# Causal attention with decay window, projection and LoRA feed-forward block

A Trainium2 kernel in raw Bass, and a series of changes to it. Each change is traced through the code, then its result is given.

The input x has 4096 rows of 256 columns, so there are 32 row tiles of 128 and 16 heads; a first stage normalises x and writes queries, keys and values, with queries and keys split into bf16 parts. Attention walks units (tile i, head h): the tensor engine scores 1024-key chunks into three two-bank slots of `s_ps`, the vector engine reduces them to `negmax`, the scalar engine exponentiates, and the tensor engine transposes the last five 128-key blocks two units later and multiplies them with values staged by GpSimd. Tiles 0 to 7 have one chunk per head, 8 to 15 two, 16 to 23 three and 24 to 31 four. A fast pass takes the maximum over the last 640 keys only; if a row sum exceeds `SUM_LIMIT`, `redo` selects a full pass with a maximum per chunk. Counting semaphores order the engines: `head_ready` and `older_ready` for scores, `max_ready`, `exp_done` in running chunk order, `job_ready` and `job_out` for transposes, and `group_done` and `group_out` for value groups.

## The inputs

The reference program's inputs, by name, type and shape:

~~~text
L0_attn_x: float32 [1, 4096, 256]
L0_attn_W_attn: float32 [256, 768]
L0_attn_W_proj: float32 [256, 256]
L0_ffn_W: float32 [256, 256]
L0_ffn_b: float32 [256]
L0_ffn_lora_down: float32 [4, 100]
L0_ffn_lora_up: float32 [50, 4]
L0_ffn_down_aux: float32 [100, 256]
L0_ffn_up_aux: float32 [256, 50]
L0_c: float32 [1, 256]
L0_wmod: float32 [256, 1536]
~~~

## The kernel

This version passes the check below. Parts that the changes do not touch are left out, as marked.

~~~python
import concourse.bass as bass
from concourse import mybir
from contextlib import ExitStack
def kernel_body(nc, x, w_attn, w_proj, ffn_wT, ffn_b, lora_downT, lora_upT, down_aux, up_auxT,
                            cond_cols, w_mod, ident_in, causal_in, decay_cols, out):
    fp32 = mybir.dt.float32
    bf16 = mybir.dt.bfloat16
    ALU = mybir.AluOpType
    ACT = mybir.ActivationFunctionType
    AX_X = mybir.AxisListType.X
    P = 128
    T, C = x.shape
    CH = C // P
    NT = T // P
    NH, HD = 16, 16
    PARTS = 3
    PAIRS = [(0, 0), (0, 1), (0, 2), (1, 0), (1, 1), (2, 0)]
    SROWS = len(PAIRS) * HD
    G = 4
    GT = G * P
    NG = NT // G
    EPS = 1e-5
    BANK = 512
    CW = 2 * BANK
    RING = 3
    WIN = 5
    VR = 8
    SCORE_SCALE = -0.25
    SUM_LIMIT = 1e37
    def chunks(i):
        return -(-(i + 1) * P // CW)
    def chunk_keys(i, c):
        n = (i + 1) * P
        return max(0, n - CW * (c + 1)), n - CW * c
    def blocks(i):
        return min(WIN, i + 1)
    def jobs(i):
        nb = blocks(i)
        return [(0, min(3, nb))] + ([(3, nb)] if nb > 3 else [])
    NCMAX = chunks(NT - 1)
    first_multi = min(i for i in range(NT) if chunks(i) > 1)
    chunk_base = [0]
    for i in range(NT):
        chunk_base.append(chunk_base[-1] + NH * chunks(i))
    older_base = [0]
    for i in range(NT):
        older_base.append(older_base[-1] + NH * (chunks(i) - 1))
    jobs_base = [0]
    for i in range(NT):
        jobs_base.append(jobs_base[-1] + len(jobs(i)) * NH)
    class Unit:
        def __init__(self, i, q, s):
            self.i, self.q, self.s = i, q, s
            self.h = q * 3 + s
            self.nc = chunks(i)
            self.buf = (i * NH + s) % RING
            self.jobs = jobs(i)
        def chunk(self, c):
            return self.h * self.nc + (chunk_base[self.i] + c)
        def units(self):
            return self.h + self.i * NH
        def older(self, c):
            return self.h * (self.nc - 1) + (older_base[self.i] + c - 1)
        def place(self, c):
            if self.nc <= 2:
                return (self.i * NH + self.s - c) % RING
            return 0 if c == 0 else 1 + (c - 1) % 2
        def place_free(self, c):
            prev = self.back(1)
            if self.nc == 1:
                n = self.chunk(0) - (RING - 1)
                return None if isinstance(n, int) and n <= 0 else n
            if self.nc == 2:
                return prev.chunk(0) + c
            if c == 0:
                return prev.chunk(0) + 1
            if c <= 2:
                last = max(range(1, prev.nc), key=lambda k: (prev.nc > 2 and k % 2 == c % 2, k))
                return prev.chunk(last) + 1
            return self.chunk(c - 2) + 1
        def slot(self):
            return (self.s - 1) % 3
        def groups_before_reuse(self):
            if isinstance(self.h, int) and self.h < 2:
                return self.i * GROUPS
            return self.q + (self.i * GROUPS + 1 + (self.s - 1) // 3)
        def groups_issued(self):
            if isinstance(self.h, int) and self.h < 2:
                return self.i * GROUPS + self.h
            return self.q + (self.i * GROUPS + (self.s + 2) // 3)
        def all_jobs(self):
            return self.h * len(self.jobs) + jobs_base[self.i]
        def back(self, lag):
            if isinstance(self.q, int):
                h = self.h - lag
                i = self.i
                if h < 0:
                    h, i = h + NH, i - 1
                return Unit(i, h // 3, h % 3) if i >= 0 else None
            s = self.s - lag
            return Unit(self.i, self.q + s // 3, s % 3)
    PEEL = 4
    def tile_units(eng, i, body):
        for h in range(PEEL):
            body(Unit(i, h // 3, h % 3), h)
        with eng.Fori(0, (NH - PEEL) // 3) as k:
            for r in range(3):
                s = PEEL + r
                body(Unit(i, k + s // 3, s % 3), None)
    TLAG = 2
    GROUPS = 1 + (NH - 1) // 3
# ... lines 112 to 119 left out
    parts_d = nc.dram_tensor("parts_d", [PARTS, 2, C, T], bf16, kind="Internal").ap()
    v_d = nc.dram_tensor("v_d", [T, C], fp32, kind="Internal").ap()
    y_d = nc.dram_tensor("y_d", [T, C], fp32, kind="Internal").ap()
# ... lines 123 to 127 left out
    with ctx:
        def sb(name, shape, dt, scope=ctx):
            return scope.enter_context(nc.sbuf_tensor(name, shape, dt))
        def sem(name):
            return ctx.enter_context(nc.semaphore(name))
# ... lines 133 to 166 left out
        with s1:
# ... lines 168 to 200 left out
            pt_ps = s1.enter_context(nc.psum_tensor("pt_ps", [P, CH, GT], fp32))
            kq_ps = s1.enter_context(nc.psum_tensor("kq_ps", [P, 4, GT], fp32))
            v_ps = s1.enter_context(nc.psum_tensor("v_ps", [P, G, C], fp32))
            w_ps = kq_ps
            KQ_OFF = [C, C + P, 0, P]
            SHIFT_A, SCALE_A, SHIFT_B, SCALE_B = range(4)
            MOD_OF = [0, 1, 3, 4]
# ... lines 208 to 212 left out
            def _(sp):
                for dst, src in ((cnd[:], cond_cols), (wmod_t, w_mod.rearrange("(h p) n -> p h n", p=P)),
                                 (wa, wa_d), (ident[:], ident_in)):
                    sp.dma_start(dst, src).then_inc(w_loaded, 16)
                def load_x(g, b):
                    sp.dma_start(xs[:, b], x_tiles[:, bass.ds(g * G, G), :]).then_inc(x_loaded[b], 16)
                load_x(0, 0)
                load_x(1, 1)
                for dst, src in ((wp_g[:], w_proj.rearrange("(h p) n -> p h n", p=P)),
                                 (wf_g[:], ffn_wT.rearrange("(h p) n -> p h n", p=P)),
                                 (ld_t[:], lora_downT), (lu_t[:], lora_upT), (da_t[:], down_aux),
                                 (ua_t[:], up_auxT), (b_row[:], ffn_b), (causal[:], causal_in)):
                    sp.dma_start(dst, src).then_inc(aux_loaded, 16)
                def body(g, b, k, first, last):
                    tok = bass.ds(g * GT, GT)
                    if last >= 2:
                        sp.wait_ge(xn_ready, g + 1)
                        load_x(g + 2, b)
                    for n, ready in ((0, high_ready), (None, v_out), (1, mid_ready), (2, low_ready)):
                        sp.wait_ge(ready, g + 1)
                        if n is None:
                            sp.dma_start(v_tiles[:, bass.ds(g * G, G), :], v_sb).then_inc(v_stored[b], 16)
                            continue
                        for kq in range(2):
                            sp.dma_start(parts_d[n, kq].rearrange("(m p) t -> p m t", p=P)[:, :, tok],
                                         part[n][:, 2 * kq:2 * kq + 2, :]).then_inc(parts_stored[b], 16)
                    sp.wait_ge(parts_stored[b], (k + 1) * 96)
                    for j, (_, kp) in enumerate(PAIRS):
                        sp.dma_start(k_stack[HD * j:HD * (j + 1), :, tok],
                                     parts_d[kp, 0, :, tok].rearrange("(h d) t -> d h t", d=HD)).then_inc(k_loaded, 16)
                for g in range(NG):
                    body(g, g % 2, g // 2, min(g, 2), min(NG - 1 - g, 2))
                sp.wait_ge(k_loaded, 16 * len(PAIRS) * NG)
                for b in range(2):
                    sp.wait_ge(v_stored[b], 16 * (NG // 2))
# ... lines 248 to 262 left out
                def body(g, b, k, first, last):
                    if first >= 2:
                        act.wait_ge(low_ready, g - 1)
                    elif first == 0:
                        act.wait_ge(v_step, V_DONE)
                    for m in range(4):
                        act.wait_ge(kq_ready, g * 4 + (m + 1))
                        nc.scalar.activation(kq32[:, b, m, :], kq_ps[:, m, :], ACT.Identity, bias=kq_bias[:, m:m + 1]
                                             ).then_inc(kq_out, 1)
                    if last >= 1:
                        if first >= 1:
                            act.wait_ge(v_ready, g)
                        half_hT(g + 1, 1 - b)
                    if first >= 1:
                        act.wait_ge(parts_stored[1 - b], (k + b) * 96)
                    act.wait_ge(kq_out, g * 4 + 4)
                    nc.scalar.copy(part[0][:], kq32[:, b]).then_inc(high_ready, 1)
                    if last >= 2:
                        std(g + 2, b)
                    act.wait_ge(rest1_ready, g + 1)
                    nc.scalar.copy(part[1][:], kq32[:, b]).then_inc(mid_ready, 1)
                paired(act, NG, body)
            @block.gpsimd
            def _(pool):
                def body(g, b, k, first, last):
                    pool.wait_ge(mid_ready, g + 1)
                    nc.gpsimd.tensor_tensor(part[2][:], kq32[:, b], part[1][:], ALU.subtract).then_inc(low_ready, 1)
                paired(pool, NG, body)
            steps = [0]
            @block.vector
            def _(dve):
                def step(ins):
                    steps[0] += 1
                    ins.then_inc(v_step, 1)
                    return steps[0]
                def serial(ins):
                    dve.wait_ge(v_step, step(ins))
# ... lines 300 to 314 left out
                for a, v in ((0, SHIFT_A), (1, SHIFT_B)):
                    for cc in range(CH):
                        n = step(nc.vector.tensor_scalar(sh_bc[:, a, cc, :], ones_t[:], mod_c[:, v, cc:cc + 1], None, ALU.mult))
                assert n == V_SH
                for v in (SCALE_A, SCALE_B):
                    serial(nc.vector.tensor_scalar_add(mod_c[:, v, :], mod_c[:, v, :], 1.0))
                dve.wait_ge(pe_step, PE_BIAS)
                for cc in range(CH):
                    step(nc.vector.tensor_scalar(wa_f[:, cc, 0:C], wa[:, cc, 0:C], mod_c[:, SCALE_A, cc:cc + 1],
                                                 SCORE_SCALE, ALU.mult, ALU.mult))
                    step(nc.vector.tensor_scalar(wa_f[:, cc, C:3 * C], wa[:, cc, C:3 * C],
                                                 mod_c[:, SCALE_A, cc:cc + 1], None, ALU.mult))
                step(nc.vector.tensor_copy(kq_bias[:, 0:2], w_ps[:, 2, 0:2]))
                step(nc.vector.tensor_scalar(kq_bias[:, 2:4], w_ps[:, 2, 2:4], SCORE_SCALE, None, ALU.mult))
                serial(nc.vector.tensor_copy(v_bias[:], w_ps[:, 1, 0:C]))
                assert steps[0] == V_BIAS
                serial(nc.vector.tensor_scalar(s2, g2, 0.0, 2.0, ALU.is_ge, ALU.mult))
                serial(nc.vector.tensor_scalar_add(s2, s2, -1.0))
                serial(nc.vector.tensor_tensor(g2, g2, s2, ALU.mult))
                serial(nc.vector.scalar_tensor_tensor(g2, g2, 0.25, s2, ALU.max, ALU.mult))
                dve.wait_ge(pe_step, PE_A2)
                assert step(nc.vector.tensor_copy(a2_t[:], w_ps[0:4, 3, 0:C])) == V_A2
# ... lines 337 to 380 left out
                def body(g, b, k, first, last):
                    if last >= 1:
                        dve.wait_ge(xnT_ready, g + 1)
                        dve.wait_ge(stats_ready, g + 2)
                        normalise(g + 1, 1 - b)
                    if last >= 2:
                        stats(g + 2, b, k + 1)
                    if last >= 1:
                        if first >= 1:
                            dve.wait_ge(v_ready, g)
                        if last >= 2:
                            dve.wait_ge(stat6_done, g + 3)
                        half_hT(g + 1, 1 - b)
                    if last >= 2:
                        means(g + 2, b)
                    dve.wait_ge(high_ready, g + 1)
                    nc.vector.tensor_tensor(kq32[:, b], kq32[:, b], part[0][:], ALU.subtract).then_inc(rest1_ready, 1)
                    dve.wait_ge(v_ready, g + 1)
                    if first >= 1:
                        dve.wait_ge(v_stored[1 - b], (k + b) * 16)
                    nc.vector.tensor_tensor(v_sb, v_ps[:], v_bias[:].unsqueeze(1).to_broadcast([P, G, C]),
                                            ALU.add).then_inc(v_out, 1)
# ... lines 403 to 448 left out
                def body(g, b, k, first, last):
                    pe.wait_ge(hT_by_act, g + 1)
                    pe.wait_ge(hT_by_dve, g + 1)
                    for m in range(4):
                        if first >= 1:
                            pe.wait_ge(kq_out, g * 4 + (m - 3))
                        for cc in range(CH):
                            mm = nc.tensor.matmul(kq_ps[:, m, :], wa_f[:, cc, KQ_OFF[m]:KQ_OFF[m] + P], hT[b][:, cc, :],
                                                  start=(cc == 0), stop=(cc == CH - 1))
                        mm.then_inc(kq_ready, 1)
                    if last >= 1:
                        transposes(g + 1)
                    if first >= 1:
                        pe.wait_ge(v_out, g)
                    for t in range(G):
                        for cc in range(CH):
                            mm = nc.tensor.matmul(v_ps[:, t, :], hT[b][:, cc, P * t:P * (t + 1)], wa_f[:, cc, 2 * C:3 * C],
                                                  start=(cc == 0), stop=(cc == CH - 1))
                    mm.then_inc(v_ready, 1)
                paired(pe, NG, body)
        redo = sb("redo", [1, 1], mybir.dt.int32)
        def attention(full):
            tag = "full_" if full else "fast_"
            s2 = ExitStack()
            q_loaded = [sem(tag + f"q_loaded{b}") for b in range(2)]
# ... lines 474 to 479 left out
            job_ready = sem(tag + "job_ready")
            job_out = sem(tag + "job_out")
            staged = sem(tag + "staged")
            group_done = sem(tag + "group_done")
            group_out = sem(tag + "group_out")
            back_ready = sem(tag + "back_ready")
            spread_ready = sem(tag + "spread_ready")
# ... lines 487 to 491 left out
            worst_ready = sem(tag + "worst_ready")
            worst_steps = 2 + 3 * NT
            with s2:
                q_stack = sb(tag + "q_stack", [SROWS, 2, NH, 2 * P], bf16, s2)
                probs = sb(tag + "probs", [P, RING, CW], fp32, s2)
                probsT = sb(tag + "probsT", [P, RING, WIN, P], fp32, s2)
                vals = sb(tag + "vals", [P, VR, C], fp32, s2)
                dec_c = sb(tag + "dec_c", [P, WIN, P], fp32, s2)
                worst = sb(tag + "worst", [P, NH], fp32, s2)
                worst_row = sb(tag + "worst_row", [P, 1], fp32, s2)
                TC = 32
                vstage0 = sb(tag + "vstage0", [P, WIN, 1, TC], fp32, s2)
                vstage = sb(tag + "vstage", [P, WIN, 3, TC], fp32, s2)
                yT_sb = sb(tag + "yT_sb", [3 * TC, GROUPS, P], fp32, s2)
                y_sb = sb(tag + "y_sb", [P, 2, C], fp32, s2)
                negmax = sb(tag + "negmax", [P, 2, NH, NCMAX], fp32, s2)
                sums = sb(tag + "sums", [P, 2, NH, NCMAX], fp32, s2)
                negtop = sb(tag + "negtop", [P, NH], fp32, s2)
                spread = sb(tag + "spread", [P, NH, NCMAX], fp32, s2)
                weight = sb(tag + "weight", [P, NH, NCMAX], fp32, s2)
                scaled = sb(tag + "scaled", [P, NH, NCMAX], fp32, s2)
                total = sb(tag + "total", [P, NH], fp32, s2)
                factor = sb(tag + "factor", [P, NH], fp32, s2)
                s_ps = s2.enter_context(nc.psum_tensor(tag + "s_ps", [P, RING, CW], fp32))
                t_ps = s2.enter_context(nc.psum_tensor(tag + "t_ps", [P, 2, BANK], fp32))
# ... lines 517 to 519 left out
                def _(sp):
                    sp.dma_start(dec_c[:], decay_cols).then_inc(decay_loaded, 16)
                    def store_y(i):
                        sp.wait_ge(y_out, i + 1)
                        sp.dma_start(y_tiles[:, i, :], y_sb[:, i % 2, :]).then_inc(y_stored[i % 2], 16)
                    for m in range(NT // 2):
                        if m >= 2:
                            sp.wait_ge(head_ready, NH * (2 * m - 2))
                            if older_base[2 * m - 2] > 0:
                                sp.wait_ge(older_ready, older_base[2 * m - 2])
                        for j, (qp, _) in enumerate(PAIRS):
                            sp.dma_start(q_stack[HD * j:HD * (j + 1), m % 2, :, :],
                                         parts_d[qp, 1, :, 2 * P * m:2 * P * (m + 1)].rearrange("(h d) t -> d h t", d=HD)
                                         ).then_inc(q_loaded[m % 2], 16)
                        if m >= VR // 2:
                            sp.wait_ge(staged, GROUPS * (2 * m - VR + WIN + 1))
                        sp.dma_start(vals[:, (2 * m) % VR:(2 * m) % VR + 2, :], v_tiles[:, 2 * m:2 * m + 2, :]
                                     ).then_inc(vals_loaded[m % 2], 16)
                        for i in (2 * m - 4, 2 * m - 3):
                            if i >= 0:
                                store_y(i)
                    for i in range(NT - 4, NT):
                        store_y(i)
                    for b in range(2):
                        sp.wait_ge(y_stored[b], 16 * (NT // 2))
                def score_chunk(pe, u, c):
                    k0, k1 = chunk_keys(u.i, c)
                    b = u.place(c)
                    need = u.place_free(c)
                    if need is not None:
                        pe.wait_ge(exp_done, need)
                    q = q_stack[:, (u.i // 2) % 2, u.h, P * (u.i % 2):P * (u.i % 2 + 1)]
                    for o in range(0, k1 - k0, BANK):
                        n = min(BANK, k1 - k0 - o)
                        diag = c == 0 and k0 + o + n == k1
                        last = nc.tensor.matmul(s_ps[:, b, o:o + n], q, k_stack[:, u.h, k0 + o:k0 + o + n],
                                                start=True, stop=not diag)
                        if diag:
                            last = nc.tensor.matmul(s_ps[:, b, o + n - P:o + n], ident_b[:], causal[:], start=False, stop=True)
                    last.then_inc(head_ready if c == 0 else older_ready, 1)
                def transpose_job(pe, u, j):
                    if j == 0:
                        pe.wait_ge(exp_done, u.chunk(0) + 1)
                    prev = u.back(1)
                    if prev is not None and j < len(prev.jobs):
                        pe.wait_ge(job_out, prev.all_jobs() + (j + 1))
                    if j == 0 and isinstance(u.h, int) and u.h == 1 and u.i > 0:
                        pe.wait_ge(y_out, u.i)
                    if j == 1:
                        pe.wait_ge(group_out, u.groups_issued())
                    w0 = min(CW, (u.i + 1) * P)
                    b0, b1 = u.jobs[j]
                    for b in range(b0, b1):
                        lo = w0 - P * (blocks(u.i) - b)
                        last = nc.tensor.transpose(t_ps[:, j, P * (b - b0):P * (b - b0 + 1)], probs[:, u.buf, lo:lo + P], ident[:])
                    last.then_inc(job_ready, 1)
                def group_heads(u):
                    return [u] if isinstance(u.h, int) and u.h == 0 else [u.back(2), u.back(1), u]
                def values_group(pe, u, b0=0, b1=WIN):
                    n = u.q + u.i * GROUPS
                    if b0 == 0:
                        after = Unit(u.i, u.q, u.s + 1)
                        pe.wait_ge(job_out, after.all_jobs())
                        pe.wait_ge(staged, n + 1)
                        if not (isinstance(n, int) and n == 0):
                            pe.wait_ge(group_out, n)
                    heads = group_heads(u)
                    vs = vstage0 if len(heads) == 1 else vstage
                    nb = blocks(u.i)
                    for b in range(b0, min(b1, nb)):
                        for j, v in enumerate(heads):
                            last = nc.tensor.matmul(g_ps[TC * j:TC * (j + 1), 0:P], vs[:, b, j, :],
                                                    probsT[:, v.slot(), b, :], start=(b == 0), stop=(b == nb - 1))
                    if b1 >= nb:
                        last.then_inc(group_done, 1)
                def turn_back(pe, i):
                    last_t = Unit(i + 1, 0, 0) if i + 1 < NT else Unit(i, (NH - 1) // 3, (NH - 1) % 3)
                    pe.wait_ge(job_out, last_t.all_jobs() + 1)
                    pe.wait_ge(group_out, GROUPS * (i + 1))
                    for g in range(GROUPS):
                        w = TC if g == 0 else 3 * TC
                        o = 0 if g == 0 else TC + 3 * TC * (g - 1)
                        last = nc.tensor.transpose(t_ps[:, 0, o:o + w], yT_sb[0:w, g, :], ident[0:w, 0:w])
                    last.then_inc(back_ready, 1)
                @block.tensor
                def _(pe):
                    def body(u, peeled):
                        t = u.back(TLAG)
                        if peeled == 0 and u.i % 2 == 0:
                            pe.wait_ge(q_loaded[(u.i // 2) % 2], 96 * (u.i // 4 + 1))
                        prev = u.back(1)
                        older = list(range(1, prev.nc)) if prev is not None else []
                        for c in older[0:2]:
                            score_chunk(pe, prev, c)
                        if peeled == 2 and u.i > 0:
                            group = Unit(u.i - 1, (NH - 1) // 3, 0)
                        elif peeled == 3:
                            group = Unit(u.i, 0, 0)
                        else:
                            group = u.back(3) if peeled is None and u.s == 0 else None
                        SPLIT = 2
                        early = group is not None and prev.nc > 2 and blocks(group.i) > SPLIT and peeled != 3
                        if early:
                            values_group(pe, group, 0, SPLIT)
                        score_chunk(pe, u, 0)
                        if early:
                            for c in older[2:]:
                                score_chunk(pe, prev, c)
                            values_group(pe, group, SPLIT)
                        if peeled == 3 and u.i > 0:
                            turn_back(pe, u.i - 1)
                        if group is not None and not early:
                            values_group(pe, group)
                        if t is not None:
                            transpose_job(pe, t, 0)
                        if not early:
                            for c in older[2:]:
                                score_chunk(pe, prev, c)
                        if t is not None and len(t.jobs) > 1:
                            transpose_job(pe, t, 1)
                    for i in range(NT):
                        tile_units(pe, i, body)
                    for c in range(1, NCMAX):
                        score_chunk(pe, Unit(NT - 1, (NH - 1) // 3, (NH - 1) % 3), c)
                    for h in (NH - 2, NH - 1):
                        for j in range(2):
                            transpose_job(pe, Unit(NT - 1, h // 3, h % 3), j)
                    values_group(pe, Unit(NT - 1, (NH - 1) // 3, 0))
                    turn_back(pe, NT - 1)
                    if not full:
                        pe.wait_ge(t_step, worst_steps)
                        nc.tensor.transpose(t_ps[0:1, 1, 0:P], worst_row[:], ident[:]).then_inc(worst_ready, 1)
                @block.scalar
                def _(act):
                    def exponential(u, c):
                        k0, k1 = chunk_keys(u.i, c)
                        b = u.place(c)
                        if full:
                            act.wait_ge(max_ready, u.chunk(c) + 1)
                        elif c == 0:
                            act.wait_ge(max_ready, u.units() + 1)
                        else:
                            act.wait_ge(older_ready, u.older(c) + 1)
                        par = u.i % 2
                        cm = c if full else 0
                        dst = src = s_ps[:, b, 0:k1 - k0]
                        if c == 0:
                            old = u.back(RING)
                            if old is not None:
                                act.wait_ge(job_ready, old.all_jobs() + len(old.jobs))
                            dst = probs[:, u.buf, 0:k1 - k0]
                        nc.scalar.activation(dst, src, ACT.Exp, bias=negmax[:, par, u.h, cm:cm + 1], scale=-1.0,
                                             accum_out=sums[:, par, u.h, c:c + 1]).then_inc(exp_done, 1)
                    def weights(i):
                        act.wait_ge(spread_ready, i + 1 - first_multi)
                        n = chunks(i)
                        nc.scalar.activation(weight[:, :, 0:n], spread[:, :, 0:n], ACT.Exp).then_inc(weight_ready, 1)
                    def body(u, peeled):
                        for c in range(u.nc):
                            exponential(u, c)
                        if full and peeled == 0 and u.i > 0 and chunks(u.i - 1) > 1:
                            weights(u.i - 1)
                    for i in range(NT):
                        tile_units(act, i, body)
                    if full:
                        weights(NT - 1)
                @block.gpsimd
                def _(pool):
                    nc.gpsimd.memset(vstage0[:], 0.0).then_inc(zeroed, 1)
                    nc.gpsimd.memset(vstage[:], 0.0).then_inc(zeroed, 1)
                    pool.wait_ge(zeroed, 2)
                    def stage(i, q, heads):
                        nb = blocks(i)
                        kt = i + 1 - nb
                        vs, h = (vstage0, 0) if heads == 1 else (vstage, q * 3 + 1)
                        done = 0
                        while done < nb:
                            r = (kt + done) % VR
                            n = min(nb - done, VR - r)
                            src = vals[:, r:r + n, bass.ds(h * HD, heads * HD)].rearrange("p b (j d) -> p b j d", d=HD)
                            last = nc.gpsimd.tensor_copy(vs[:, done:done + n, :, 0:HD], src)
                            done += n
                        last.then_inc(staged, 1)
                    def last_group(i):
                        pool.wait_ge(group_done, GROUPS * i + GROUPS - 1)
                        stage(i, GROUPS - 2, 3)
                    def body(u, peeled):
                        if peeled == 0 and u.i > 0:
                            last_group(u.i - 1)
                        if peeled == 1:
                            if u.i % 2 == 0:
                                pool.wait_ge(vals_loaded[(u.i // 2) % 2], 16 * (u.i // 4 + 1))
                            stage(u.i, 0, 1)
                        if peeled is None and u.s == 1:
                            k = u.q - 1
                            pool.wait_ge(group_done, k + (GROUPS * u.i + 1))
                            stage(u.i, k, 3)
                    for i in range(NT):
                        tile_units(pool, i, body)
                    last_group(NT - 1)
                tsteps = [0]
                @block.vector
                def _(dve):
                    dve.wait_ge(decay_loaded, 16)
                    def serial(ins):
                        tsteps[0] += 1
                        ins.then_inc(t_step, 1)
                        dve.wait_ge(t_step, tsteps[0])
                    def evacuate(u, j):
                        if u is None or j >= len(u.jobs):
                            return
                        if j == 0:
                            need = u.groups_before_reuse()
                            if not isinstance(need, int) or need > 0:
                                dve.wait_ge(group_done, need)
                        dve.wait_ge(job_ready, u.all_jobs() + (j + 1))
                        b0, b1 = u.jobs[j]
                        src = t_ps[:, j, 0:P * (b1 - b0)].rearrange("p (b q) -> p b q", q=P)
                        d0 = WIN - blocks(u.i) + b0
                        nc.vector.tensor_tensor(probsT[:, u.slot(), b0:b1, :], src, dec_c[:, d0:d0 + b1 - b0, :],
                                                ALU.mult).then_inc(job_out, 1)
                    def maximum(u, c):
                        k0, k1 = chunk_keys(u.i, c)
                        b = u.place(c)
                        if c == 0:
                            dve.wait_ge(head_ready, u.units() + 1)
                        else:
                            dve.wait_ge(older_ready, u.older(c) + 1)
                        lo = 0 if full else max(0, k1 - k0 - P * WIN)
                        nc.vector.tensor_reduce(out=negmax[:, u.i % 2, u.h, c:c + 1], in_=s_ps[:, b, lo:k1 - k0],
                                                axis=AX_X, op=ALU.min).then_inc(max_ready, 1)
                    if not full:
                        serial(nc.vector.memset(worst[:], 0.0))
                    def spreads(i):
                        n = chunks(i)
                        dve.wait_ge(max_ready, chunk_base[i + 1])
                        if i > first_multi:
                            dve.wait_ge(weight_ready, i - first_multi)
                        serial(nc.vector.tensor_reduce(out=negtop[:], in_=negmax[:, i % 2, :, 0:n], axis=AX_X, op=ALU.min))
                        nc.vector.tensor_tensor(spread[:, :, 0:n], negtop[:].unsqueeze(2).to_broadcast([P, NH, n]),
                                                negmax[:, i % 2, :, 0:n], ALU.subtract).then_inc(spread_ready, 1)
                    def factors(i):
                        n = chunks(i)
                        dve.wait_ge(exp_done, chunk_base[i + 1])
                        if not full:
                            serial(nc.vector.reduce_sum(total[:], sums[:, i % 2, :, 0:n], axis=AX_X))
                            serial(nc.vector.tensor_tensor(worst[:], worst[:], total[:], ALU.max))
                            serial(nc.vector.reciprocal(factor[:], total[:]))
                            return
# ... lines 769 to 781 left out
                                                t_ps[:, 0, :].rearrange("p (h w) -> p h w", w=TC)[:, :, 0:HD],
                                                factor[:].unsqueeze(2).to_broadcast([P, NH, HD]), ALU.mult).then_inc(y_out, 1)
                    def group_to_sb(u):
                        n = u.q + u.i * GROUPS
                        dve.wait_ge(group_done, n + 1)
                        if u.i > 0 and isinstance(u.h, int) and u.h == 0:
                            dve.wait_ge(back_ready, u.i)
                        w = TC * len(group_heads(u))
                        nc.vector.tensor_copy(yT_sb[0:w, u.q, :], g_ps[0:w, 0:P]).then_inc(group_out, 1)
                    def body(u, peeled):
                        t = u.back(TLAG)
                        prev = u.back(1)
                        older = list(range(1, prev.nc)) if full and prev is not None else []
                        for c in older[0:1]:
                            maximum(prev, c)
                        if not full:
                            maximum(u, 0)
                        if peeled == 2 and u.i > 0:
                            group_to_sb(Unit(u.i - 1, (NH - 1) // 3, 0))
                        if peeled == 3:
                            if u.i > 0:
                                finish(u.i - 1)
                            group_to_sb(Unit(u.i, 0, 0))
                        if peeled is None and u.s == 0:
                            group_to_sb(u.back(3))
                        evacuate(t, 0)
                        for c in older[1:2]:
                            maximum(prev, c)
                        evacuate(t, 1)
                        for c in older[2:]:
                            maximum(prev, c)
                        if full:
                            maximum(u, 0)
                        if u.i > 0:
                            if full and peeled == 0 and chunks(u.i - 1) > 1:
                                spreads(u.i - 1)
                            if peeled == 1:
                                factors(u.i - 1)
                    for i in range(NT):
                        tile_units(dve, i, body)
                    end = Unit(NT - 1, NH // 3, NH % 3)
                    for c in range(1, NCMAX if full else 1):
                        maximum(end.back(1), c)
                    for lag in range(TLAG, 0, -1):
                        for j in range(2):
                            evacuate(end.back(lag), j)
                    group_to_sb(Unit(NT - 1, (NH - 1) // 3, 0))
                    if full:
                        spreads(NT - 1)
                    factors(NT - 1)
                    finish(NT - 1)
                    if not full:
                        serial(nc.vector.tensor_reduce(out=worst_row[:], in_=worst[:], axis=AX_X, op=ALU.max))
                        nc.vector.wait_ge(worst_ready, 1)
                        serial(nc.vector.tensor_reduce(out=worst_row[0:1, :], in_=t_ps[0:1, 1, 0:P], axis=AX_X, op=ALU.max))
                        serial(nc.vector.tensor_scalar(redo[:], worst_row[0:1, :], SUM_LIMIT, None, ALU.is_gt))
        attention(False)
        again = nc.values_load(redo[0:1, 0:1], min_val=0, max_val=1)
# ... lines 840 to 842 left out
        NB = NT // B3
# ... lines 844 to 859 left out
        with s3:
# ... lines 861 to 872 left out
            yT_ps = s3.enter_context(nc.psum_tensor("yT_ps", [P, 2, B3, CH, P], fp32))
            at_ps = s3.enter_context(nc.psum_tensor("at_ps", [P, 2, B3, C], fp32))
            nT_ps = s3.enter_context(nc.psum_tensor("nT_ps", [P, 2, B3, CH, P], fp32))
            ff_ps = s3.enter_context(nc.psum_tensor("ff_ps", [P, 2, B3, C], fp32))
            block = s3.enter_context(nc.Block())
            @block.sync
            def _(sp):
                def load(m):
                    sp.dma_start(yy[:, m % 2], y_tiles[:, B3 * m:B3 * (m + 1), :]).then_inc(xy_loaded[m % 2], 16)
                    sp.dma_start(x_sb[:, m % 2], x_tiles[:, B3 * m:B3 * (m + 1), :]).then_inc(xy_loaded[m % 2], 16)
                load(0)
                load(1)
                for m in range(NB):
                    if m + 2 < NB:
                        sp.wait_ge(x2_done, m + 1)
                        load(m + 2)
                    sp.wait_ge(o_ready, m + 1)
                    sp.dma_start(out_tiles[:, B3 * m:B3 * (m + 1), :], o_sb[:, m % 2]).then_inc(o_stored[m % 2], 16)
                for b in range(2):
                    sp.wait_ge(o_stored[b], 16 * (NB // 2))
# ... lines 893 to 934 left out
            def _(act):
                def half_a(m):
                    b = m % 2
                    act.wait_ge(yT_ready, m + 1)
                    if m >= 2:
                        act.wait_ge(att_ready, m - 1)
                    nc.scalar.copy(yT[:, b], yT_ps[:, b]).then_inc(yT_out, 1)
                    act.wait_ge(var_ready, m + 1)
                    if m >= 2:
                        act.wait_ge(n_ready, m - 1)
                    nc.scalar.activation(sd3[:, b, :], mv3[:, b, :, 1], ACT.Sqrt, bias=eps_t[:, 0:1]).then_inc(dev_ready, 1)
                def half_b(m):
                    b = m % 2
                    act.wait_ge(nT_ready, m + 1)
                    if m >= 2:
                        act.wait_ge(ff_ready, m - 1)
                    nc.scalar.copy(nT[:, b], nT_ps[:, b]).then_inc(nT_out, 1)
                half_a(0)
                for m in range(NB):
                    if m + 1 < NB:
                        half_a(m + 1)
                    half_b(m)
            @block.gpsimd
            def _(pool):
                for m in range(NB):
                    b = m % 2
                    pool.wait_ge(x2_done, m + 1)
                    if m >= 2:
                        pool.wait_ge(o_ready, m - 1)
                    nc.gpsimd.tensor_tensor(x2b[:, b], x2[:, b], f_bias[:].unsqueeze(1).to_broadcast([P, B3, C]),
                                            ALU.add).then_inc(biased, 1)
# ... lines 966 to 968 left out
                def serial(ins):
                    rsteps[0] += 1
                    ins.then_inc(r_step, 1)
                    dve.wait_ge(r_step, rsteps[0])
# ... lines 973 to 1011 left out
def kernel(**inputs):
# ... lines 1013 to 1016 left out
    def a(name):
        return _np.asarray(inputs[name])
    P, WIN, LENGTH, ECHOIC = 128, 5, 512, 16
    ramp = _np.linspace(0.0, 1.0, LENGTH - ECHOIC + 1).astype(_np.float32)
    decay = 1.0 - _np.power(ramp, _np.float32(1.0 / _np.e))
    decay = _np.concatenate([_np.ones(ECHOIC - 1), decay]).astype(_np.float32)
    dist = _np.arange(P)[:, None] + P * (WIN - 1) - _np.arange(P * WIN)[None, :]
    rows = _np.where((dist >= 0) & (dist < LENGTH), decay[_np.clip(dist, 0, LENGTH - 1)], 0).astype(_np.float32)
    cols = rows.reshape(P, WIN, P).transpose(2, 1, 0)
    bf16 = _mybir.dt.np(_mybir.dt.bfloat16)
    causal = _np.where(_np.arange(P)[None, :] > _np.arange(P)[:, None], 1e30, 0.0).astype(bf16)
    ins = {
        "x": a("L0_attn_x")[0],
        "w_attn": a("L0_attn_W_attn"), "w_proj": a("L0_attn_W_proj"),
        "ffn_wT": a("L0_ffn_W").T, "ffn_b": a("L0_ffn_b")[None, :],
        "lora_downT": a("L0_ffn_lora_down").T, "lora_upT": a("L0_ffn_lora_up").T,
        "down_aux": a("L0_ffn_down_aux"), "up_auxT": a("L0_ffn_up_aux").T,
# ... lines 1034 to 1038 left out
    for name, v in ins.items():
        v = _np.ascontiguousarray(v)
        arrays[f"{name}_dram"] = v
        args.append(nc.dram_tensor(f"{name}_dram", v.shape, _mybir.dt.from_np(v.dtype), kind="ExternalInput").ap())
    out = nc.dram_tensor("out_dram", ins["x"].shape, _mybir.dt.float32, kind="ExternalOutput").ap()
    kernel_body(nc, *args, out)
    r = _run(nc, [arrays], core_ids=[0])
    return r.results[0]["out_dram"][None]
~~~

## The check

Each version is built for the chip and then run in the instruction-level simulator with its race detector on. The run must end, and the outputs must be finite and agree with the reference within bounds. A version can fail by a data race (a PSUM bank conflict among them), a semaphore race, a deadlock, NaN or inf, wrong values, a read of memory that it has not written, or a refusal by the build. The simulator fills memory that was never written with NaN and refuses most reads of bytes that still belong to an earlier tile.

## Change 1, to the kernel above

~~~diff
--- before.py
+++ after.py
@@ -20,6 +20,7 @@
     GT = G * P
     NG = NT // G
     EPS = 1e-5
+    PV_E, PV_L, NO_E, NO_L, LAZY = "aSOb01", "SP01", "S0O1", "S01", 1
     BANK = 512
     CW = 2 * BANK
     RING = 3
@@ -791,10 +792,11 @@
                     def body(u, peeled):
                         t = u.back(TLAG)
                         prev = u.back(1)
+                        lazy = u.nc <= 2 and LAZY
                         older = list(range(1, prev.nc)) if full and prev is not None else []
                         for c in older[0:1]:
                             maximum(prev, c)
-                        if not full:
+                        if not full and not lazy:
                             maximum(u, 0)
                         if peeled == 2 and u.i > 0:
                             group_to_sb(Unit(u.i - 1, (NH - 1) // 3, 0))
@@ -805,6 +807,8 @@
                         if peeled is None and u.s == 0:
                             group_to_sb(u.back(3))
                         evacuate(t, 0)
+                        if not full and lazy:
+                            maximum(u, 0)
                         for c in older[1:2]:
                             maximum(prev, c)
                         evacuate(t, 1)
~~~

In the fast pass, for tiles whose `u.nc` is at most 2, the vector engine now issues `maximum(u, 0)` after `evacuate(t, 0)` instead of at the top of the body. Two things are to be checked: whether the waits ahead of `maximum(u, 0)` on `group_done` and `job_ready` can be met without `max_ready` for u, and whether `max_ready` still counts heads in the order `exponential` expects.

`evacuate(t, 0)`, with t two units behind u, waits on `group_done` and `job_ready`. The tensor body of u supplies `job_ready`, through `transpose_job(pe, t, 0)`, and that body or an earlier one supplies `group_done`, through `values_group`. Ahead of them, `score_chunk(pe, u, 0)` needs `exp_done` at `chunk(0) - 2` for one chunk, which is unit u-3, or at `prev.chunk(0)` for two, which is all of u-2. Chunk 1 of `prev` and the transpose need `t.chunk(0) + 1`. The value group needs `job_out` through u-3, evacuated in the vector body of u-1. Those exponentials use maxima through u-2 and no later one, so the vector queue reaches `maximum(u, 0)`.

In the fast pass `older` is empty, and `not lazy` and `lazy` exclude each other, so each body issues one `maximum`. Bodies run in unit order, also at tile 16 where `lazy` turns false. `max_ready` therefore reaches `u.units() + 1`, or 16·i + h + 1, at u's own reduction, as `exponential` expects. The later read is still safe: a slot is rewritten only after `exp_done` for u, and that exponential follows `max_ready`.

Verdict: it passes the check.

Result: the version passed the check.

## Change 2, on top of change 1

~~~diff
--- before.py
+++ after.py
@@ -20,7 +20,7 @@
     GT = G * P
     NG = NT // G
     EPS = 1e-5
-    PV_E, PV_L, NO_E, NO_L, LAZY = "aSOb01", "SP01", "S0O1", "S01", 1
+    PV_E, PV_L, NO_E, NO_L, LAZY = "aSOb01", "SP01", "S0O1", "0S1", 1
     BANK = 512
     CW = 2 * BANK
     RING = 3
@@ -620,24 +620,27 @@
                             group = u.back(3) if peeled is None and u.s == 0 else None
                         SPLIT = 2
                         early = group is not None and prev.nc > 2 and blocks(group.i) > SPLIT and peeled != 3
-                        if early:
-                            values_group(pe, group, 0, SPLIT)
-                        score_chunk(pe, u, 0)
-                        if early:
-                            for c in older[2:]:
-                                score_chunk(pe, prev, c)
-                            values_group(pe, group, SPLIT)
+                        order = (PV_E if early else PV_L) if group is not None else (NO_E if prev is not None and prev.nc > 2 else NO_L)
                         if peeled == 3 and u.i > 0:
-                            turn_back(pe, u.i - 1)
-                        if group is not None and not early:
-                            values_group(pe, group)
-                        if t is not None:
-                            transpose_job(pe, t, 0)
-                        if not early:
-                            for c in older[2:]:
-                                score_chunk(pe, prev, c)
-                        if t is not None and len(t.jobs) > 1:
-                            transpose_job(pe, t, 1)
+                            order = order[:order.index("S") + 1] + "B" + order[order.index("S") + 1:]
+                        for o in order:
+                            if o == "a":
+                                values_group(pe, group, 0, SPLIT)
+                            if o == "b":
+                                values_group(pe, group, SPLIT)
+                            if o == "P":
+                                values_group(pe, group)
+                            if o == "S":
+                                score_chunk(pe, u, 0)
+                            if o == "O":
+                                for c in older[2:]:
+                                    score_chunk(pe, prev, c)
+                            if o == "B":
+                                turn_back(pe, u.i - 1)
+                            if o == "0" and t is not None:
+                                transpose_job(pe, t, 0)
+                            if o == "1" and t is not None and len(t.jobs) > 1:
+                                transpose_job(pe, t, 1)
                     for i in range(NT):
                         tile_units(pe, i, body)
                     for c in range(1, NCMAX):
~~~

The tensor engine's body now follows an order string per unit, and units with no group and few chunks run `transpose_job(t, 0)` before `score_chunk(u, 0)`. Two things are to be checked: whether that earlier transpose's waits on `exp_done` and `job_out` can be met before u is scored, and whether the chosen string issues every chunk in `older[2:]`, including when `peeled == 3`.

A unit with no group and `prev.nc` at most 2 gets `NO_L`, "0S1". Its leading `transpose_job(pe, t, 0)` waits for `exp_done` at `t.chunk(0) + 1` and for `job_out` of job 0 of unit u-3. The scores and the maximum behind that exponential belong to bodies through u-2, and unit u-3 is evacuated in the vector body of u-1. Both waits are met without a score of u.

`PV_E` and `NO_E` contain "O"; `PV_L = "SP01"` does not. At `peeled == 3` the group is `Unit(u.i, 0, 0)` and `early` is false, so the string is "SBP01". Up to three chunks `older[2:]` is empty, but at tile 24 it is [3], and chunk 3 of head 2 is never scored.

`older_base[24]` is 128 + 256 = 384. Heads 0 and 1 add 6 and head 2 adds 2, giving `older_ready` 392; `exponential` for head 2, chunk 3 needs 384 + 6 + 2 + 1 = 393. In body 4 the tensor engine first scores chunk 1 of head 3, whose `place_free` is 768 + 8 + 3 + 1 = 780, satisfied only by that same exponential. Every further `older_ready` increment lies behind this wait, so both engines stop.

Verdict: it deadlocks.

Result: the version deadlocked.

~~~text
DeadlockException: Deadlock detected!
simulate(): machine quiescent with 7 timeline(s) still parked — deadlock:
  Core 0: PE waits for ACT, ACT waits for PE.
  The program has branches, so an instruction said to be still to come may never run.
  Core 0: PE is stuck at I-48026 (FusedRegOps, just before kernel.py:556): fast_exp_done (Sem136) is 779 and must be >= 780. ACT I-15401 (Activation, kernel.py:675) would add 1, but ACT is stuck at it; 212 more instructions would add to it.
  Core 0: ACT is stuck at I-15401 (Activation, kernel.py:675): fast_older_ready (Sem134) is 392 and must be >= 393. PE I-8743 (Matmult, kernel.py:556) would add 1, but comes 4 instructions after I-48026, where PE is stuck; 151 more instructions would add to it.
[cut]
~~~

## Change 3, to the kernel above

This one passes the check and is taken as given; later changes start from it.

~~~diff
--- before.py
+++ after.py
@@ -590,8 +590,7 @@
                         for j, v in enumerate(heads):
                             last = nc.tensor.matmul(g_ps[TC * j:TC * (j + 1), 0:P], vs[:, b, j, :],
                                                     probsT[:, v.slot(), b, :], start=(b == 0), stop=(b == nb - 1))
-                    if b1 >= nb:
-                        last.then_inc(group_done, 1)
+                    last.then_inc(group_done, 1)
                 def turn_back(pe, i):
                     last_t = Unit(i + 1, 0, 0) if i + 1 < NT else Unit(i, (NH - 1) // 3, (NH - 1) % 3)
                     pe.wait_ge(job_out, last_t.all_jobs() + 1)
@@ -607,40 +606,25 @@
                         t = u.back(TLAG)
                         if peeled == 0 and u.i % 2 == 0:
                             pe.wait_ge(q_loaded[(u.i // 2) % 2], 96 * (u.i // 4 + 1))
-                        prev = u.back(1)
-                        older = list(range(1, prev.nc)) if prev is not None else []
-                        for c in older[0:2]:
-                            score_chunk(pe, prev, c)
+                        score_chunk(pe, u, 0)
+                        if peeled is None and u.s == 0:
+                            values_group(pe, u.back(3))
                         if peeled == 2 and u.i > 0:
-                            group = Unit(u.i - 1, (NH - 1) // 3, 0)
-                        elif peeled == 3:
-                            group = Unit(u.i, 0, 0)
-                        else:
-                            group = u.back(3) if peeled is None and u.s == 0 else None
-                        SPLIT = 2
-                        early = group is not None and prev.nc > 2 and blocks(group.i) > SPLIT and peeled != 3
-                        if early:
-                            values_group(pe, group, 0, SPLIT)
-                        score_chunk(pe, u, 0)
-                        if early:
-                            for c in older[2:]:
-                                score_chunk(pe, prev, c)
-                            values_group(pe, group, SPLIT)
-                        if peeled == 3 and u.i > 0:
-                            turn_back(pe, u.i - 1)
-                        if group is not None and not early:
-                            values_group(pe, group)
+                            values_group(pe, Unit(u.i - 1, (NH - 1) // 3, 0))
+                        if peeled == 3:
+                            if u.i > 0:
+                                turn_back(pe, u.i - 1)
+                            values_group(pe, Unit(u.i, 0, 0))
                         if t is not None:
                             transpose_job(pe, t, 0)
-                        if not early:
-                            for c in older[2:]:
-                                score_chunk(pe, prev, c)
+                        if u.nc > 1:
+                            score_chunk(pe, u, 1)
                         if t is not None and len(t.jobs) > 1:
                             transpose_job(pe, t, 1)
+                        for c in range(2, u.nc):
+                            score_chunk(pe, u, c)
                     for i in range(NT):
                         tile_units(pe, i, body)
-                    for c in range(1, NCMAX):
-                        score_chunk(pe, Unit(NT - 1, (NH - 1) // 3, (NH - 1) % 3), c)
                     for h in (NH - 2, NH - 1):
                         for j in range(2):
                             transpose_job(pe, Unit(NT - 1, h // 3, h % 3), j)
~~~

## Change 4, on top of change 3

~~~diff
--- before.py
+++ after.py
@@ -544,9 +544,9 @@
                         sp.wait_ge(y_stored[b], 16 * (NT // 2))
                 def score_chunk(pe, u, c):
                     k0, k1 = chunk_keys(u.i, c)
-                    b = u.place(c)
-                    need = u.place_free(c)
-                    if need is not None:
+                    b = (chunk_base[u.i] + c + u.s * u.nc) % RING
+                    need = u.chunk(c) - (RING - 1)
+                    if not isinstance(need, int) or need > 0:
                         pe.wait_ge(exp_done, need)
                     q = q_stack[:, (u.i // 2) % 2, u.h, P * (u.i % 2):P * (u.i % 2 + 1)]
                     for o in range(0, k1 - k0, BANK):
@@ -575,18 +575,17 @@
                     last.then_inc(job_ready, 1)
                 def group_heads(u):
                     return [u] if isinstance(u.h, int) and u.h == 0 else [u.back(2), u.back(1), u]
-                def values_group(pe, u, b0=0, b1=WIN):
+                def values_group(pe, u):
                     n = u.q + u.i * GROUPS
-                    if b0 == 0:
-                        after = Unit(u.i, u.q, u.s + 1)
-                        pe.wait_ge(job_out, after.all_jobs())
-                        pe.wait_ge(staged, n + 1)
-                        if not (isinstance(n, int) and n == 0):
-                            pe.wait_ge(group_out, n)
+                    after = Unit(u.i, u.q, u.s + 1)
+                    pe.wait_ge(job_out, after.all_jobs())
+                    pe.wait_ge(staged, n + 1)
+                    if not (isinstance(n, int) and n == 0):
+                        pe.wait_ge(group_out, n)
                     heads = group_heads(u)
                     vs = vstage0 if len(heads) == 1 else vstage
                     nb = blocks(u.i)
-                    for b in range(b0, min(b1, nb)):
+                    for b in range(nb):
                         for j, v in enumerate(heads):
                             last = nc.tensor.matmul(g_ps[TC * j:TC * (j + 1), 0:P], vs[:, b, j, :],
                                                     probsT[:, v.slot(), b, :], start=(b == 0), stop=(b == nb - 1))
@@ -606,6 +605,10 @@
                         t = u.back(TLAG)
                         if peeled == 0 and u.i % 2 == 0:
                             pe.wait_ge(q_loaded[(u.i // 2) % 2], 96 * (u.i // 4 + 1))
+                        prev = u.back(1)
+                        older = list(range(1, prev.nc)) if prev is not None else []
+                        for c in older[0:2]:
+                            score_chunk(pe, prev, c)
                         score_chunk(pe, u, 0)
                         if peeled is None and u.s == 0:
                             values_group(pe, u.back(3))
@@ -617,14 +620,14 @@
                             values_group(pe, Unit(u.i, 0, 0))
                         if t is not None:
                             transpose_job(pe, t, 0)
-                        if u.nc > 1:
-                            score_chunk(pe, u, 1)
+                        for c in older[2:]:
+                            score_chunk(pe, prev, c)
                         if t is not None and len(t.jobs) > 1:
                             transpose_job(pe, t, 1)
-                        for c in range(2, u.nc):
-                            score_chunk(pe, u, c)
                     for i in range(NT):
                         tile_units(pe, i, body)
+                    for c in range(1, NCMAX):
+                        score_chunk(pe, Unit(NT - 1, (NH - 1) // 3, (NH - 1) % 3), c)
                     for h in (NH - 2, NH - 1):
                         for j in range(2):
                             transpose_job(pe, Unit(NT - 1, h // 3, h % 3), j)
@@ -729,8 +732,7 @@
                             dve.wait_ge(head_ready, u.units() + 1)
                         else:
                             dve.wait_ge(older_ready, u.older(c) + 1)
-                        lo = 0 if full else max(0, k1 - k0 - P * WIN)
-                        nc.vector.tensor_reduce(out=negmax[:, u.i % 2, u.h, c:c + 1], in_=s_ps[:, b, lo:k1 - k0],
+                        nc.vector.tensor_reduce(out=negmax[:, u.i % 2, u.h, c:c + 1], in_=s_ps[:, b, 0:k1 - k0],
                                                 axis=AX_X, op=ALU.min).then_inc(max_ready, 1)
                     if not full:
                         serial(nc.vector.memset(worst[:], 0.0))
~~~

Older chunks are scored in the next unit's body again, `score_chunk` takes slot and `exp_done` threshold from a running chunk count, and `maximum` reduces whole chunks. Two things are to be checked: whether that threshold frees each `s_ps` slot when `score_chunk(pe, u, 0)` precedes `older[2:]`, and whether `score_chunk` writes the slot that `maximum` and `exponential` read through `u.place(c)`.

The new slot equals `u.chunk(c)` mod 3, because h and s agree mod 3, and issuing chunk n waits for `exp_done` at n - 2, so for exponential n - 3, the last in that slot. With four chunks and `prev.chunk(0)` = m, `score_chunk(pe, u, 0)` is m + 4, takes the slot of m + 1 and waits for m + 2 exponentials. Chunk m + 3, issued after it, takes the slot of m and waits for m + 1. The threshold fits the writer's own numbering in either order.

`maximum` and `exponential` still read `u.place(c)`. The two numberings agree through tile 8, head 0, chunk 0, where both give 128 mod 3 = 2. Chunk 1 of that head is written to 129 mod 3 = 0 but read from (128 - 1) mod 3 = 1. In the same tensor body, head 1, chunk 0 is written to 130 mod 3 = 1, after waiting for `exp_done` at 130 - 2 = 128, which tiles 0 to 7 satisfy. The exponential of head 0, chunk 1 waits only for `older_ready` at 1, raised just before that write. It reads slot 1 while the tensor engine writes the same bank, and no wait separates them.

Verdict: it fails with a data race.

Result: the version failed with a data race.

~~~text
PsumBankConflict: PSUM bank conflict (core 0): Activation READ(fast_s_ps) and the earlier PE WRITE(fast_s_ps) both use PSUM bank 2, partitions 0-31, and nothing orders them: the earlier instruction is PE instruction #1536 and engine Activation is only synchronized with PE instructions through #1535. Two engines may not access one 2048-byte PSUM bank within the same 32-partition quadrant at the same time, reads included and whether or not their bytes overlap (here partitions 0-127 on PE and 0-127 on Activation): the bank is one single-ported RAM per partition and the hardware does not arbitrate. On trn2 the NEFF runs to completion and NRT reports TRAINIUM_NC_ERROR_TYPE_PSUM_COLLISION (NRT_EXEC_COMPLETED_WITH_ERR, code 1004), a colliding read can return corrupted data and a colliding Activation or DVE write is mostly dropped; measured for every pairing of a PE write, an Activation read or write and a DVE read or write in one block, clean across quadrants and across banks. Order the two with a semaphore wait, or put them on different banks. (neuron-cc's scheduler fences such pairs, in a pass concourse does not run; Tile serializes the accesses to each PSUM bank.)
[cut]
~~~
